# A change to a kernel

A Trainium2 kernel in Tile for eight cores. Each change is traced through the code before it is run; then its result is given, and at the end why.

## The inputs

From the reference program:

~~~python
kernel_name = 'mk_adj_ffn_d1_adj_r2_b4f3a0'
_drawn_inputs = setup_float32
def setup_float32(seed: int=0):
    np.random.seed(seed)
    _w = jnp.asarray
    def _rec_inputs():
        import jax
        import jax.numpy as jnp
        _gk = jax.random.key(0)
        x = -0.0002928 + 1 * jax.random.normal(jax.random.fold_in(_gk, 1), (3327, 256), jnp.float32)
        _a = jax.random.bernoulli(jax.random.fold_in(_gk, 2), 0.00480914, (3327, 3327))
        _af = _a.astype(jnp.float32)
        adj = _af
        return (x, adj)
    x, adj = _rec_inputs()
    def _L0_gnn_setup():
        import jax, jax.numpy as jnp
        import numpy as np
        N = 4096
        D_IN = 256
        HEADS = 8
        DPH = 256 // HEADS
        EDGE_P = 0.01
        key = jax.random.key(0)
        k1, k2, k3 = jax.random.split(key, 3)
        H = jax.random.normal(k1, (N, D_IN), dtype=jnp.float32)
        adj = (jax.random.uniform(k2, (N, N)) < EDGE_P).astype(jnp.float32)
        limit = float(np.sqrt(6.0 / (D_IN + DPH)))
        W = jax.random.uniform(k3, (HEADS, D_IN, DPH), jnp.float32, -limit, limit)
        b = jnp.zeros((HEADS, DPH), jnp.float32)
        return {'H': H, 'adj': adj, 'W': W, 'b': b}
    _L0_gnn_all = _L0_gnn_setup()
    _L0_gnn_in = {k: v for k, v in _L0_gnn_all.items() if k in ('W', 'b')}
    del _L0_gnn_all
    def _L0_ffn_setup():
        import jax, jax.numpy as jnp
        import numpy as np
        B, S, D, H, E = (4, 512, 256, 1024, 8)
        key = jax.random.key(0)
        ks = jax.random.split(key, 7)
        scale = 1.0 / np.sqrt(D)
        return {'x': jax.random.normal(ks[0], (B, S, D), dtype=jnp.float32), 'Wg': jax.random.normal(ks[1], (D, E), dtype=jnp.float32) * scale, 'bg': jnp.zeros((E,), dtype=jnp.float32), 'W1': jax.random.normal(ks[2], (E, D, H), dtype=jnp.float32) * scale, 'b1': jnp.zeros((E, H), dtype=jnp.float32), 'W2': jax.random.normal(ks[3], (E, H, D), dtype=jnp.float32) * (1.0 / np.sqrt(H)), 'b2': jnp.zeros((E, D), dtype=jnp.float32)}
    _L0_ffn_all = _L0_ffn_setup()
    _L0_ffn_in = {k: v for k, v in _L0_ffn_all.items() if k in ('Wg', 'bg', 'W1', 'b1', 'W2', 'b2')}
    del _L0_ffn_all
    return {'x': x, 'adj': adj, 'L0_gnn_W': _L0_gnn_in['W'], 'L0_gnn_b': _L0_gnn_in['b'], 'L0_ffn_Wg': _L0_ffn_in['Wg'], 'L0_ffn_bg': _L0_ffn_in['bg'], 'L0_ffn_W1': _L0_ffn_in['W1'], 'L0_ffn_b1': _L0_ffn_in['b1'], 'L0_ffn_W2': _L0_ffn_in['W2'], 'L0_ffn_b2': _L0_ffn_in['b2']}
def setup_float32(seed=0):
    import zlib
    import numpy as np
    out = dict(_drawn_inputs(seed))
    spreads = {'L0_gnn_b': (0.0, 0.403),
     'L0_ffn_bg': (0.0, 0.721),
     'L0_ffn_b1': (0.0, 0.8),
     'L0_ffn_b2': (0.0, 0.8)}
    factors = {}
    for name, (base, spread) in spreads.items():
        noise = np.random.default_rng([zlib.crc32(name.encode()), seed]).standard_normal(out[name].shape)
        drawn = base * np.exp(spread * noise) if base else spread * noise
        out[name] = jnp.asarray(drawn.astype(out[name].dtype))
    for name, factor in factors.items():
        out[name] = (out[name] * factor).astype(out[name].dtype)
    return out
def setup_inputs():
    return {k: jnp.asarray(v).astype(jnp.bfloat16) for k, v in setup_float32(0).items()}
~~~

## The kernel

This version passes the check below. Parts that the changes do not touch are left out, as marked.

~~~python
import numpy as np
import ml_dtypes
import concourse.bass as bass
import concourse.tile as tile
from concourse import mybir
from concourse.libnrt import PhysicalAddress, get_dma_mask_from_physical, logical_to_physical_core_id
F32, BF16, F16, I32 = mybir.dt.float32, mybir.dt.bfloat16, mybir.dt.float16, mybir.dt.int32
ALU = mybir.AluOpType
ACTF = mybir.ActivationFunctionType
AX = mybir.AxisListType
ET = mybir.EngineType
N, D, E, H = 3327, 256, 8, 1024
TP, NT = 104, 4
R = TP * NT
NC = 26
# ... lines 16 to 24 stand in the diff
def row_start(r):
    return r * (N - R) // 7
# ... lines 27 to 49 stand in the diff
    V, S, G, PE = nc.vector, nc.scalar, nc.gpsimd, nc.tensor
    out = outs[0]
    x, adj = ins["x"], ins["adj"]
    cb, cf = _consts()
    cb_d = nc.inline_tensor(cb, name="cb")
    cf_d = nc.inline_tensor(cf, name="cf")
    with (
        tc.sbuf_pool(name="const", bufs=1) as cp,
        tc.sbuf_pool(name="big", bufs=1) as bp,
        tc.sbuf_pool(name="work", bufs=3) as wp,
        tc.psum_pool(name="pp", bufs=1) as pp,
        tc.manual_schedule(),
    ):
        cbf = cp.tile([128, cb.shape[1]], BF16, name="cbf")
        ident = cbf[:, 0:128]
# ... lines 65 to 72 stand in the diff
            return 128 * c - (c >= 4)
        def load_x(c0, c1, eng=S):
            lo = chunk_row(c0)
            eng.dma_start(xr[:, c0:c1, :], x[lo:lo + (c1 - c0) * 128, :].rearrange("(c p) d -> p c d", p=128))
        def load_adj(c0, c1):
            lo = chunk_row(c0)
            nc.sync.dma_start_transpose(at[:, c0:c1, :], adj[bass.ds(start, R), lo:lo + (c1 - c0) * 128])
        xl = bp.tile([TP + 1, NT, D], BF16, name="xl")
        gw = cp.tile([128, 2, 8, 32], BF16, name="gw")
# ... lines 82 to 88 stand in the diff
        G.dma_start(br[80:82, :], ins["L0_gnn_b"][:, :].rearrange("h e -> (h e)").rearrange("(c p) -> c p", p=128))
# ... lines 90 to 103 stand in the diff
        S.preload_act_table_set("natural_log_exp_and_others")
        pid = nc.sync.partition_id()
        start = nc.sync.snap((pid * (N - R)) // 7, min_val=0, max_val=N - R)
        load_adj(*GROUPS[0])
        load_adj(*GROUPS[1])
        nc.sync.dma_start(cbf[:], cb_d[:, :])
        load_x(*GROUPS[3], nc.sync)
        load_gw(0)
        load_gw(1)
        load_adj(*GROUPS[2])
        nc.sync.dma_start(xl[0:TP, :, :], x[bass.ds(start, R), :].rearrange("(t p) d -> p t d", t=NT))
# ... lines 115 to 137 stand in the diff
        zt = bp.tile([128, 2, R], BF16, name="zt")
        epst = cp.tile([128, 1], F32, name="epst")
        G.memset(epst[:], EPS)
# ... lines 141 to 143 left out
        x2 = [pp.tile([TP, 2, D], F32, name=f"x2{i}") for i in range(2)]
        def misc(shape, dtype, name):
            return pp.tile(shape, dtype, name=name, tag="misc")
        wps = misc([128, 512], F32, "wps")
        for _ in range(15):
# ... lines 149 to 155 left out
        def stats(g, prev):
            c0, c1 = GROUPS[g]
            n = c1 - c0
            st = wp.tile([128, n, 6], F32, name="st", tag="st")
            mv = wp.tile([128, n, 2], F32, name="mv", tag="mv")
            for i in range(n):
# ... lines 162 to 169 stand in the diff
            rstd = rstd_of(mv[:, :, 1], n, 128, "rstd")
            nmr = wp.tile([128, n], F32, name="nmr", tag="nmr")
            return mv, rstd, nmr
        def minus(mv, rstd, nmr):
            V.scalar_tensor_tensor(nmr[:], mv[:, :, 0], -1.0, rstd[:], op0=ALU.mult, op1=ALU.mult)
        def norm(g, sts):
            mv, rstd, nmr = sts
            c0, c1 = GROUPS[g]
            for c in range(c0, c1):
                i = c - c0
                m = NE[g][i]
                if m == "A":
                    S.activation(xn[:, c, :], xr[:, c, :], ACTF.Identity,
                                 bias=nmr[:, i:i + 1], scale=rstd[:, i:i + 1])
                else:
                    (V if m == "V" else G).tensor_scalar(
                        xn[:, c, :], xr[:, c, :], mv[:, i, 0:1], rstd[:, i:i + 1],
                        op0=ALU.subtract, op1=ALU.mult)
# ... lines 188 to 194 stand in the diff
        with (
            tc.psum_pool(name="ptr", bufs=2) as ptr,
            tc.psum_pool(name="pz", bufs=1) as pz,
        ):
            zps = [pz.tile([128, R], F32, name=f"zps{k}") for k in range(2)]
            def mac(c):
                for k in range(2):
                    PE.matmul(zps[k][:], lhsT=xn[:, c, k * 128:(k + 1) * 128], rhs=at[:, c, :],
# ... lines 203 to 207 left out
            def prep_a():
# ... lines 209 to 211 left out
                for a in range(2):
                    for k in range(2):
                        PE.transpose(pr["wtp"][:, a, k * 128:(k + 1) * 128], gwf[k][:, a * 128:(a + 1) * 128], ident)
            def prep_b():
                pb = pr["cm"]
                V.tensor_scalar(nbc[:, :, 0:8], pb[:, 0:64].rearrange("p (e c) -> p e c", c=8),
                                -1.0, None, op0=ALU.mult)
                V.tensor_scalar(nbc[:, :, 8:10], pb[:, 64:80].rearrange("p (e c) -> p e c", c=2),
                                -1.0, None, op0=ALU.mult)
# ... lines 221 to 226 stand in the diff
                    PE.matmul(pr["cm"][:], lhsT=onesd, rhs=wg[:, k, :], start=(k == 0), stop=(k == 1))
                pr["xl"] = ptr.tile([128, 2, R], BF16, name="xltp", tag="tr")
                for k in range(2):
                    for t in range(NT):
                        PE.transpose(pr["xl"][:, k, t * TP:(t + 1) * TP], xl[0:TP, t, k * 128:(k + 1) * 128],
# ... lines 232 to 251 left out
            def prep_x2():
                for i in range(2):
                    PE.matmul(x2[i][:].rearrange("p t d -> p (t d)"), lhsT=ident1,
                              rhs=xl[:, 2 * i:2 * i + 2, :].rearrange("p t d -> p (t d)"), start=True, stop=False)
            def prep_lg():
                lg = misc([TP, NT, 2, E], F32, "lg")
                PE.matmul(lg[:].rearrange("p t h e -> p (t h e)"), lhsT=ones[0:1, 0:TP], rhs=zrow,
                          start=True, stop=False)
                for t in range(NT):
                    for k in range(2):
# ... lines 262 to 267 stand in the diff
                if g < NG:
                    mv = stats(g, sts.get(g - 1))
                else:
                    minus(*sts[g - 1])
                if g >= 1:
                    norm(g - 1, sts.pop(g - 1))
# ... lines 274 to 284 stand in the diff
                if g == 2:
                    prep_a()
# ... lines 287 to 293 left out
            HR = R // 2
            for h in range(2):
# ... lines 296 to 302 stand in the diff
        PT = bp.tile([128, NQ, R], BF16, name="PT")
        slB = bp.tile([128, R], F16, name="slB")
        xs = bp.tile([128, NQ, 2, 128], BF16, name="xs")
        yb = bp.tile([128, NQ, D], BF16, name="yb")
        with (
            tc.psum_pool(name="ph", bufs=2) as ph,
            tc.psum_pool(name="p1", bufs=1) as p1,
        ):
            def misc2(shape, dtype, name):
                return p1.tile(shape, dtype, name=name, tag="yt")
# ... lines 313 to 318 left out
            for t in range(NT):
                for k in range(2):
                    PE.matmul(lg[:, t, :, :], lhsT=zt[:, k, t * TP:(t + 1) * TP], rhs=gh[:, :, k, :],
                              start=False, stop=(t == NT - 1 and k == 1))
            def dummies(n):
                d = ph.tile([128, 512], F32, name="dmy", tag="hp")
                for _ in range(n):
# ... lines 326 to 332 stand in the diff
            ls = cp.tile([TP, NT, E], F32, name="ls")
            V.tensor_copy(ls[:], lg[:, :, 0, :])
            for t in range(NT):
                V.bn_aggr(mv2[:, t, :], st2[:, t, :])
            V.tensor_tensor(ls[:], ls[:], lg[:, :, 1, :], op=ALU.add)
            rstd2 = rstd_of(mv2[:, :, 1], NT, TP, "rstd2")
# ... lines 339 to 345 stand in the diff
            def xn2_of(t):
                S.activation(xn2[:, t, :], x2[t // 2][:, t % 2, :], ACTF.Identity,
                             bias=nmr2[:, t:t + 1], scale=rstd2[:, t:t + 1])
            xn2_of(0)
            xn2_of(1)
            def bct(a, p=TP):
                return a.unsqueeze(2).broadcast_to([p, NT, E])
            oh = cp.tile([TP, NT, E], F32, name="oh")
            ohb = cp.tile([TP, NT, E], BF16, name="ohb")
            fi = cp.tile([TP, NT], F32, name="fi")
            V.tensor_tensor(oh[:], l[:], bct(mx[:]), op=ALU.is_equal)
            V.tensor_tensor(oh[:], oh[:], w8v, op=ALU.mult)
            V.tensor_reduce(fi[:], oh[:], axis=AX.X, op=ALU.max)
            V.tensor_tensor(ohb[:], w8v, bct(fi[:]), op=ALU.is_equal)
            PE.matmul(cnt[0:TP, 0, :], lhsT=tri, rhs=ohb[:].rearrange("p t e -> p (t e)"), start=False, stop=False)
            for t in range(NT - 1):
                PE.matmul(rk[:, t + 1:, :], lhsT=ones[0:TP, 0:TP],
# ... lines 363 to 372 stand in the diff
            xn2_of(2)
            xn2_of(3)
            se = cp.tile([TP, NT], F32, name="se")
            sc16 = cp.tile([TP, NT], F16, name="sc16")
            scs = cp.tile([128, NQ], F32, name="scs")
            rs = cp.tile([TP, NT, E], F32, name="rs")
            rr = cp.tile([TP, NT], F32, name="rr")
            V.tensor_tensor(rs[:], rk, ohb[:], op=ALU.mult)
            V.tensor_reduce(rr[:], rs[:], axis=AX.X, op=ALU.add)
            um = cp.tile([TP, NT], F32, name="um")
            slo = cp.tile([TP, NT], F32, name="slo")
            M = E * CAP
            def one_hots(lo, hi):
                for t in range(NT):
                    V.tensor_scalar(P[:, t, lo:hi], codes[0:TP, lo:hi], rr[:, t:t + 1], None, op0=ALU.is_equal)
            one_hots(0, 128)
            V.tensor_reduce(se[:], dl[:], axis=AX.X, op=ALU.add)
            with nc.allow_low_precision(reason="score in fp16"):
                V.reciprocal(sc16[:], se[:])
            ge = cp.tile([128, E, NOV], F32, name="ge")
# ... lines 393 to 448 stand in the diff
                for k, xp in enumerate((xpa, xpb)):
                    for t in range(NT):
                        PE.matmul(xp[:], lhsT=xn2[:, t, k * 128:(k + 1) * 128], rhs=P[:, t, 0:128],
                                  start=(t == 0), stop=(t == NT - 1))
                    (S.copy if k == 0 else V.tensor_copy)(xs[:, 0, k, :], xp[:])
                one_hots(128, 256)
                one_hots(256, M)
            def counts():
                for t in range(NT):
                    PE.matmul(cnt[:, 1, 0:E], lhsT=ones[0:TP, :], rhs=ohb[:, t, :], start=(t == 0), stop=(t == NT - 1))
            def scores(q, dst):
# ... lines 460 to 524 stand in the diff
                    S.activation(yb[:, q, 0:128], yt[:, 0:128], ACTF.Copy, scale=scs[:, q:q + 1])
# ... lines 526 to 594 stand in the diff
        with tc.collective(replica_groups=[list(range(8))], shared_outs=[every[:]], sems=8) as cc:
            for arm in tc.SwitchCoreId([ET.Pool, ET.SP], n=256):
                rank = arm.logical % 8
                phys = [logical_to_physical_core_id(arm.logical - rank + r, arm.node_id_4) for r in range(8)]
                masks = [get_dma_mask_from_physical(phys[r], phys[0]) for r in range(8)]
                if rank == 0:
# ... lines 601 to 609 stand in the diff
~~~

## The check

Each version is built for the chip and then run in the instruction-level simulator with its race detector on. The run must end, and the outputs must be finite and agree with the reference within bounds. A version can fail by a data race, a semaphore race, a deadlock, NaN or inf, wrong values, a read of memory that it has not written, or a refusal by the build. The simulator fills memory that was never written with NaN and refuses most reads of bytes that still belong to an earlier tile. Tile gives a tile its slot at its first write; tiles of one tag take their slots in the order in which the code first writes them, while other ready work may be reordered; a deadlock over slots is found when the kernel is built.

## Change 1, to the kernel above

~~~diff
--- before.py
+++ after.py
@@ -16,9 +16,11 @@
 GROUPS = [(c, min(c + 4, NC)) for c in range(0, NC, 4)]
 CAP = 64
 NOV = 6
-NB = E + NOV
-NQ = NB // 2
-SLOTS = NB * CAP
+EARLY = 5
+NJ = 2 * NOV
+NQ = 7
+NL = E // 2 + NOV
+SLOTS = NQ * 2 * CAP
 FAR = 4096.0
 CODE = 512
 EPS = 1e-5
@@ -27,23 +29,23 @@
 def input_shard_spec():
     return {}
 def _consts():
-    c = np.zeros((128, 128 + TP + 128 + 128 + 32 + TP), np.float32)
+    c = np.zeros((128, 128 + TP + 128 + 128 + TP), np.float32)
     c[:, :128] = np.eye(128)
     k, m = np.meshgrid(np.arange(TP), np.arange(TP), indexing="ij")
     c[:TP, 128:128 + TP] = (k < m)
     c[:, 128 + TP:256 + TP] = 1.0
     c[:, 256 + TP:384 + TP] = 1.0 / D
-    c[:, 384 + TP:416 + TP] = np.tile(CODE * np.arange(E) - 2048, NT)
-    c[:, 416 + TP:] = np.eye(128)[:, :TP]
-    c[TP, 416 + TP:] = 1.0
+    c[:, 384 + TP:] = np.eye(128)[:, :TP]
+    c[TP, 384 + TP:] = 1.0
     w8 = np.tile(8.0 - np.arange(E), NT)
-    jr = np.repeat(np.arange(NOV), E)
+    late = np.arange(E) >= EARLY
+    jr = (np.arange(NJ)[:, None] - NOV * late[None, :]).reshape(-1)
     thr = np.tile(np.arange(1, NOV + 1) * CAP, E)
-    ex = np.tile(np.arange(E), NOV)
-    k64 = CODE * np.arange(E) - 2048 - (FAR + CAP * (E - 1))
-    f = np.concatenate([w8, jr, thr, ex, np.ones(E), k64])
+    ex = (np.arange(E)[None, :] - EARLY * (np.arange(NJ) >= NOV)[:, None]).reshape(-1)
+    k64 = CODE * np.arange(E) - 2048 - (FAR + CAP * (E - 1)) - CAP * NOV * late
+    f = np.concatenate([w8, jr, thr, ex, np.arange(E) != EARLY, k64])
     f = np.broadcast_to(f, (128, f.size))
-    f = np.concatenate([f, np.arange(128)[:, None] + 128 * np.arange(NQ)[None, :]], axis=1)
+    f = np.concatenate([f, np.arange(128)[:, None] + 128 * np.arange(NL)[None, :]], axis=1)
     return c.astype(ml_dtypes.bfloat16), np.ascontiguousarray(f.astype(np.float32))
 def kernel(tc, ins, outs):
     nc = tc.nc
@@ -65,8 +67,7 @@
         tri = cbf[0:TP, 128:128 + TP]
         ones = cbf[:, 128 + TP:256 + TP]
         onesd = cbf[:, 256 + TP:384 + TP]
-        e64row = cbf[0:1, 384 + TP:416 + TP]
-        ident1 = cbf[0:TP + 1, 416 + TP:416 + 2 * TP]
+        ident1 = cbf[0:TP + 1, 384 + TP:384 + 2 * TP]
         xr = bp.tile([128, NC, D], BF16, name="xr")
         at = bp.tile([128, NC, R], BF16, name="at")
         def chunk_row(c):
@@ -82,7 +83,7 @@
         gwf = [gw[:, k, :, :].rearrange("p h e -> p (h e)") for k in range(2)]
         br = cp.tile([82, 128], BF16, name="br")
         wg = cp.tile([128, 2, E], BF16, name="wg")
-        bg = cp.tile([TP, E], BF16, name="bg")
+        bg = cp.tile([128, E], BF16, name="bg")
         cfs = cp.tile([128, cf.shape[1]], F32, name="cfs")
         G.dma_start(br[0:64, :], ins["L0_ffn_b1"][:, :].rearrange("e (c p) -> (e c) p", p=128))
         G.dma_start(br[64:80, :], ins["L0_ffn_b2"][:, :].rearrange("e (c p) -> (e c) p", p=128))
@@ -90,14 +91,18 @@
         G.dma_start(wg[:], ins["L0_ffn_Wg"][:, :].rearrange("(k p) e -> p k e", p=128))
         G.dma_start(xl[TP:TP + 1, :, :], ins["L0_gnn_b"][:, :].rearrange("h e -> (h e)").unsqueeze(0).unsqueeze(0)
                     .broadcast_to([1, NT, D]))
-        G.dma_start(bg[:], ins["L0_ffn_bg"][:].unsqueeze(0).broadcast_to([TP, E]))
+        G.dma_start(bg[:], ins["L0_ffn_bg"][:].unsqueeze(0).broadcast_to([128, E]))
         def load_gw(k):
             nc.sync.dma_start(gw[:, k, :, :], ins["L0_gnn_W"][:, k * 128:(k + 1) * 128, :].rearrange("h p e -> p h e"))
-        w1 = bp.tile([128, E, 2, H], BF16, name="w1")
-        w2 = bp.tile([128, E, 8, D], BF16, name="w2")
-        def load_w(e):
-            nc.sync.dma_start(w1[:, e, :, :], ins["L0_ffn_W1"][e].rearrange("(k p) h -> p k h", p=128))
-            nc.sync.dma_start(w2[:, e, :, :], ins["L0_ffn_W2"][e].rearrange("(c p) d -> p c d", p=128))
+        w1 = [bp.tile([128, n, 2, H], BF16, name=f"w1{i}") for i, n in enumerate((EARLY, E - EARLY))]
+        w2 = [bp.tile([128, n, 8, D], BF16, name=f"w2{i}") for i, n in enumerate((EARLY, E - EARLY))]
+        def at_place(w, p):
+            return w[p // EARLY][:, p % EARLY]
+        pmi = cp.tile([1, 1], I32, name="pmi")
+        def load_w(p, packed):
+            e = nc.sync.snap((packed // 8 ** (7 - p)) % 8, min_val=0, max_val=7)
+            nc.sync.dma_start(at_place(w1, p), ins["L0_ffn_W1"][bass.ds(e, 1)].rearrange("o (k p) h -> p (o k) h", p=128))
+            nc.sync.dma_start(at_place(w2, p), ins["L0_ffn_W2"][bass.ds(e, 1)].rearrange("o (c p) d -> p (o c) d", p=128))
         load_x(0, 2, nc.sync)
         load_x(2, 4)
         load_x(4, 12)
@@ -115,23 +120,25 @@
         load_x(*GROUPS[4], nc.sync)
         load_adj(*GROUPS[3])
         load_x(*GROUPS[5], nc.sync)
-        load_adj(*GROUPS[4])
-        load_x(*GROUPS[6], nc.sync)
-        load_adj(*GROUPS[5])
-        nc.sync.dma_start(cfs[:], cf_d[:, :])
-        load_adj(*GROUPS[6])
-        for e in range(E):
-            load_w(e)
+        def load_rest():
+            load_adj(*GROUPS[4])
+            load_x(*GROUPS[6], nc.sync)
+            load_adj(*GROUPS[5])
+            nc.sync.dma_start(cfs[:], cf_d[:, :])
+            packed = nc.values_load(pmi[0:1, 0:1], engines=(ET.SP,), min_val=0, max_val=8 ** 8 - 1)
+            load_adj(*GROUPS[6])
+            for p in range(E):
+                load_w(p, packed)
         codes = cp.tile([128, E * CAP], F16, name="codes")
-        iota = cp.tile([128, NOV * CAP], F16, name="iota")
+        iota = cp.tile([128, NJ * CAP], F16, name="iota")
         ident16 = cp.tile([TP, TP], F16, name="ident16")
         w8v = cfs[0:TP, 0:32].rearrange("p (t e) -> p t e", e=E)
-        jrs = cfs[:, 32:80].rearrange("p (j e) -> p j e", e=E)
-        thrs = cfs[:, 80:128].rearrange("p (e i) -> p e i", i=NOV)
-        exs = cfs[:, 128:176].rearrange("p (j e) -> p j e", e=E)
-        on8 = cfs[:, 176:184]
-        k64 = cfs[0:TP, 184:192]
-        iop = cfs[:, 192:192 + NQ]
+        jrs = cfs[:, 32:128].rearrange("p (j e) -> p j e", e=E)
+        thrs = cfs[:, 128:176].rearrange("p (e i) -> p e i", i=NOV)
+        exs = cfs[:, 176:272].rearrange("p (j e) -> p j e", e=E)
+        on8 = cfs[:, 272:280]
+        k64 = cfs[:, 280:288]
+        iop = cfs[:, 288:288 + NL]
         wov1 = bp.tile([128, 4, 2, H], BF16, name="wov1")
         wov2 = bp.tile([128, 4, 8, D], BF16, name="wov2")
         xn = bp.tile([128, NC, D], BF16, name="xn")
@@ -162,8 +169,12 @@
                 V.bn_stats(st[:, i, :], xr[:, c0 + i, :])
                 if i == 1 and prev is not None:
                     minus(*prev)
+                if g >= 2:
+                    next(steps, None)
             for i in range(n):
                 V.bn_aggr(mv[:, i, :], st[:, i, :])
+                if g >= 2:
+                    next(steps, None)
             return mv
         def scales(g, mv):
             n = GROUPS[g][1] - GROUPS[g][0]
@@ -188,7 +199,21 @@
                 if c == 4:
                     V.memset(xn[0:1, c, :], 0.0)
         nbc = cp.tile([128, E, 10], F32, name="nbc")
+        nbp = cp.tile([128, E, 10], F32, name="nbp")
+        bp8 = cp.tile([128, 4, 10, E], F32, name="bp8")
         gbc = cp.tile([128, 2], F32, name="gbc")
+        ia = cp.tile([128, E, E], F32, name="ia")
+        ib = cp.tile([128, E, E], F32, name="ib")
+        G.iota(ia[:], [[1, E], [0, E]], base=0, channel_multiplier=0, allow_small_or_imprecise_dtypes=True)
+        G.iota(ib[:], [[0, E], [1, E]], base=0, channel_multiplier=0, allow_small_or_imprecise_dtypes=True)
+        r0 = cp.tile([128, E, E], F32, name="r0")
+        r1 = cp.tile([128, E, E], F32, name="r1")
+        place = cp.tile([128, E], F32, name="place")
+        op8 = cp.tile([128, E, E], F32, name="op8")
+        crow = cp.tile([1, NT * E], BF16, name="crow")
+        lrow = cp.tile([128, E], F32, name="lrow")
+        eights = cp.tile([1, E], F32, name="eights")
+        G.memset(eights[:], 8.0)
         xlt = bp.tile([128, 2, R], BF16, name="xlt")
         wgh = cp.tile([128, 2, 2, E], BF16, name="wgh")
         gh = cp.tile([128, 2, 2, E], BF16, name="gh")
@@ -221,6 +246,33 @@
                 V.tensor_copy(gbc[:], pb[:, 80:82])
                 pr["wt"] = cp.tile([128, 2, D], BF16, name="wt")
                 S.copy(pr["wt"][:], pr["wtp"][:])
+            def places():
+                b1 = bg[:].unsqueeze(1).broadcast_to([128, E, E])
+                b0 = bg[:].unsqueeze(2).broadcast_to([128, E, E])
+                r2 = cp.tile([128, E, E], F32, name="r2")
+                pm = cp.tile([1, E, E], F32, name="pm")
+                pr1 = cp.tile([1, E], F32, name="pr1")
+                pr2 = cp.tile([1, E], F32, name="pr2")
+                V.tensor_tensor(r1[:], ia[:], ib[:], op=ALU.is_gt)
+                yield V.tensor_tensor(r0[:], b1, b0, op=ALU.is_ge)
+                V.tensor_tensor(r2[:], b1, b0, op=ALU.is_gt)
+                yield V.tensor_tensor(r0[:], r0[:], r1[:], op=ALU.mult)
+                yield V.tensor_tensor(r0[:], r0[:], r2[:], op=ALU.max)
+                yield V.tensor_reduce(place[:], r0[:], axis=AX.X, op=ALU.add)
+                yield V.tensor_tensor(op8[:], ia[:], place[:].unsqueeze(1).broadcast_to([128, E, E]), op=ALU.is_equal)
+                V.tensor_scalar(crow[:].rearrange("p (t e) -> p t e", e=E),
+                                place[0:1, :].unsqueeze(1).broadcast_to([1, NT, E]),
+                                float(CODE), -2048.0, op0=ALU.mult, op1=ALU.add)
+                yield V.tensor_tensor(pm[:], op8[0:1], ib[0:1], op=ALU.mult)
+                V.tensor_scalar(lrow[:], place[:], float(CODE), CAP - 2048.0, op0=ALU.mult, op1=ALU.add)
+                yield V.tensor_reduce(pr1[:], pm[:], axis=AX.X, op=ALU.add)
+                yield V.tensor_tensor_scan(pr2[:], eights[:], pr1[:], 0.0, op0=ALU.mult, op1=ALU.add)
+                yield V.tensor_copy(pmi[:], pr2[:, E - 1:E])
+            def biases(h):
+                G.tensor_tensor(bp8[:], op8[:, 4 * h:4 * h + 4].unsqueeze(2).broadcast_to([128, 4, 10, E]),
+                                nbc[:].rearrange("p e c -> p c e").unsqueeze(1).broadcast_to([128, 4, 10, E]), op=ALU.mult)
+            def biases2(h):
+                V.tensor_reduce(nbp[:, 4 * h:4 * h + 4, :], bp8[:], axis=AX.X, op=ALU.add)
             def prep_c():
                 pr["cm"] = misc([128, E], F32, "cm")
                 for k in range(2):
@@ -262,6 +314,7 @@
                         PE.matmul(lg[:, t, :, :], lhsT=xlt[:, k, t * TP:(t + 1) * TP], rhs=wgh[:, :, k, :],
                                   start=False, stop=False)
                 return lg
+            steps = places()
             sts = {}
             NG = len(GROUPS)
             for g in range(NG + 1):
@@ -274,11 +327,19 @@
                 if g < NG:
                     sts[g] = scales(g, mv)
                 if g == 3:
+                    for _ in steps:
+                        pass
+                    load_rest()
                     prep_b()
                 if g == 4:
                     prep_d()
+                    biases(0)
                 if g == 5:
                     prep_f()
+                    biases2(0)
+                    biases(1)
+                if g == 6:
+                    biases2(1)
                 if g >= 1:
                     for c in range(*GROUPS[g - 1]):
                         mac(c)
@@ -296,7 +357,7 @@
                 V.tensor_copy(zt[:, 0, h * HR:(h + 1) * HR], zps[0][:, h * HR:(h + 1) * HR])
                 S.copy(zt[:, 1, h * HR:(h + 1) * HR], zps[1][:, h * HR:(h + 1) * HR])
         G.iota(codes[:], [[CODE, E], [1, CAP]], base=-2048, channel_multiplier=0, allow_small_or_imprecise_dtypes=True)
-        G.iota(iota[:], [[1, NOV * CAP]], base=E * CAP, channel_multiplier=0, allow_small_or_imprecise_dtypes=True)
+        G.iota(iota[:], [[1, NJ * CAP]], base=E * CAP, channel_multiplier=0, allow_small_or_imprecise_dtypes=True)
         G.tensor_copy(ident16[:], ident[0:TP, 0:TP])
         xn2 = bp.tile([TP, NT, D], BF16, name="xn2")
         P = bp.tile([TP, NT, SLOTS], BF16, name="P")
@@ -326,7 +387,7 @@
                     PE.matmul(d[:], lhsT=warm[:, 0:128], rhs=warm[:], start=True, stop=True)
             cnt = misc2([128, 2, 32], F32, "cnt")
             rk = cnt[0:TP, 0, :].rearrange("p (t e) -> p t e", e=E)
-            PE.matmul(cnt[0:TP, 0, :], lhsT=ones[0:1, 0:TP], rhs=e64row, start=True, stop=False)
+            PE.matmul(cnt[0:TP, 0, :], lhsT=ones[0:1, 0:TP], rhs=crow[:], start=True, stop=False)
             dummies(10)
             for t in range(NT):
                 V.bn_stats(st2[:, t, :], x2[t // 2][:, t % 2, :])
@@ -339,7 +400,7 @@
             l = cp.tile([TP, NT, E], F32, name="l")
             V.tensor_tensor(l[:], ls[:], rstd2[:].unsqueeze(2).broadcast_to([TP, NT, E]), op=ALU.mult)
             nmr2 = cp.tile([TP, NT], F32, name="nmr2")
-            V.tensor_tensor(l[:], l[:], bg[:].unsqueeze(1).broadcast_to([TP, NT, E]), op=ALU.add)
+            V.tensor_tensor(l[:], l[:], bg[0:TP, :].unsqueeze(1).broadcast_to([TP, NT, E]), op=ALU.add)
             V.scalar_tensor_tensor(nmr2[:], mv2[:, :, 0], -1.0, rstd2[:], op0=ALU.mult, op1=ALU.mult)
             mx = cp.tile([TP, NT], F32, name="mx")
             V.tensor_reduce(mx[:], l[:], axis=AX.X, op=ALU.max)
@@ -363,10 +424,6 @@
                           rhs=ohb[:, t:t + 1, :].broadcast_to([TP, NT - 1 - t, E]),
                           start=False, stop=(t == NT - 2))
             dummies(5)
-            lim = cp.tile([TP, NT], F32, name="lim")
-            V.tensor_scalar(lim[:], fi[:], -float(CODE), float(CODE * E - 2048 + CAP), op0=ALU.mult, op1=ALU.add)
-            lo0 = cp.tile([TP, NT], F32, name="lo0")
-            V.tensor_scalar(lo0[:], fi[:], float(CODE - CAP), 2048.0 - (CODE - CAP) * E, op0=ALU.mult, op1=ALU.add)
             dl = cp.tile([TP, NT, E], F32, name="dl")
             V.tensor_tensor(dl[:], l[:], bct(mx[:]), op=ALU.subtract)
             S.activation(dl[:], dl[:], ACTF.Exp)
@@ -393,56 +450,94 @@
             ke = cp.tile([128, E], F32, name="ke")
             ki = cp.tile([128, E], F32, name="ki")
             kx = cp.tile([128, E], F32, name="kx")
+            kp = cp.tile([128, E], F32, name="kp")
             kb = cp.tile([TP, E], F32, name="kb")
+            ct = cp.tile([128, E], F32, name="ct")
+            lm = cp.tile([TP, NT, E], F32, name="lm")
+            lim = cp.tile([TP, NT], F32, name="lim")
             shi = cp.tile([TP, NT], F32, name="shi")
             sl16 = cp.tile([TP, NT], F16, name="sl16")
-            a0 = cp.tile([128, NOV, E], F32, name="a0")
-            a1 = cp.tile([128, NOV, E], F32, name="a1")
-            bov = cp.tile([128, NOV, 10], F32, name="bov")
-            bpr = cp.tile([128, NOV, 10, E], F32, name="bpr")
-            exf = cp.tile([1, NOV], F32, name="exf")
-            exi = cp.tile([1, NOV + 1], I32, name="exi")
+            a0 = cp.tile([128, NJ, E], F32, name="a0")
+            a1 = cp.tile([128, NJ, E], F32, name="a1")
+            bov = cp.tile([128, 6, 10], F32, name="bov")
+            bpr = bp8
+            exf = cp.tile([1, NJ + 3], F32, name="exf")
+            exi = cp.tile([1, NJ + 3], I32, name="exi")
             def bj(a):
-                return a.unsqueeze(1).broadcast_to([128, NOV, E])
+                return a.unsqueeze(1).broadcast_to([128, NJ, E])
+            def block_biases(js, ks):
+                n = len(js)
+                G.tensor_tensor(bpr[:, 0:n], a0[:, js[0]:js[0] + n].unsqueeze(2).broadcast_to([128, n, 10, E]),
+                                nbp[:].rearrange("p e c -> p c e").unsqueeze(1).broadcast_to([128, n, 10, E]),
+                                op=ALU.mult)
+                return lambda: V.tensor_reduce(bov[:, ks[0]:ks[0] + n], bpr[:, 0:n], axis=AX.X, op=ALU.add)
+            def late_one_hots(q, j):
+                lo = q * 128
+                for t in range(NT):
+                    yield V.tensor_scalar(P[:, t, lo:lo + 128], iota[0:TP, j * CAP:j * CAP + 128], shi[:, t:t + 1], None,
+                                          op0=ALU.is_equal)
             def last_tables():
-                yield V.tensor_tensor(ge[:], cnt[:, 1, 0:E].unsqueeze(2).broadcast_to([128, E, NOV]), thrs,
-                                      op=ALU.is_gt)
-                yield V.tensor_reduce(ke[:], ge[:], axis=AX.X, op=ALU.add)
-                V.tensor_tensor(um[:], rr[:], lim[:], op=ALU.is_ge)
-                V.tensor_tensor(slo[:], rr[:], lo0[:], op=ALU.add)
-                yield V.tensor_tensor_scan(ki[:], on8, ke[:], 0.0, op0=ALU.mult, op1=ALU.add)
+                V.tensor_tensor(r0[:], op8[:], cnt[:, 1, 0:E].unsqueeze(1).broadcast_to([128, E, E]), op=ALU.mult)
+                yield V.tensor_tensor(lm[:], ohb[:], lrow[0:TP, :].unsqueeze(1).broadcast_to([TP, NT, E]), op=ALU.mult)
+                V.tensor_reduce(ct[:], r0[:], axis=AX.X, op=ALU.add)
+                yield V.tensor_reduce(lim[:], lm[:], axis=AX.X, op=ALU.add)
+                V.tensor_tensor(ge[:], ct[:].unsqueeze(2).broadcast_to([128, E, NOV]), thrs, op=ALU.is_gt)
+                yield V.tensor_tensor(um[:], rr[:], lim[:], op=ALU.is_ge)
+                V.tensor_reduce(ke[:], ge[:], axis=AX.X, op=ALU.add)
+                yield V.scalar_tensor_tensor(slo[:], lim[:], -0.875, rr[:], op0=ALU.mult, op1=ALU.add)
+                V.tensor_tensor_scan(ki[:], on8, ke[:], 0.0, op0=ALU.mult, op1=ALU.add)
+                yield V.tensor_scalar(slo[:], slo[:], 312.0, None, op0=ALU.add)
+                V.tensor_tensor(kx[:], ki[:], ke[:], op=ALU.subtract)
+                yield V.tensor_tensor(a1[:], jrs, bj(ki[:]), op=ALU.is_ge)
+                V.tensor_tensor(a0[:], jrs, bj(kx[:]), op=ALU.is_ge)
+                yield V.scalar_tensor_tensor(kp[:], kx[:], float(CAP), k64, op0=ALU.mult, op1=ALU.subtract)
+                V.tensor_tensor(a0[:], a0[:], a1[:], op=ALU.subtract)
+                yield V.tensor_tensor(r1[0:TP], op8[0:TP].rearrange("p a e -> p e a"),
+                                      kp[0:TP, :].unsqueeze(1).broadcast_to([TP, E, E]), op=ALU.mult)
+                bias = block_biases(range(4), range(4))
+                V.tensor_tensor(a1[0:1], a0[0:1], exs[0:1], op=ALU.mult)
+                V.tensor_scalar(exf[:, NJ + 2:NJ + 3], ki[0:1, EARLY - 1:EARLY], -4.0, 0.0, op0=ALU.add, op1=ALU.max)
+                V.tensor_copy(exf[:, NJ:NJ + 1], ki[0:1, EARLY - 1:EARLY])
+                yield V.tensor_reduce(kb[:], r1[0:TP], axis=AX.X, op=ALU.add)
+                V.tensor_reduce(exf[:, 0:NJ], a1[0:1], axis=AX.X, op=ALU.add)
+                V.tensor_copy(exf[:, NJ + 1:NJ + 2], ki[0:1, E - 1:E])
+                V.tensor_tensor(exf[:, NJ + 2:NJ + 3], exf[:, NJ + 2:NJ + 3], ki[0:1, E - 1:E], op=ALU.add)
+                yield V.tensor_tensor(rs[:], ohb[:], kb[:].unsqueeze(1).broadcast_to([TP, NT, E]), op=ALU.mult)
+                V.tensor_copy(exi[:], exf[:])
+                yield V.tensor_reduce(shi[:], rs[:], axis=AX.X, op=ALU.add)
                 V.scalar_tensor_tensor(slo[:], um[:], FAR, slo[:], op0=ALU.mult, op1=ALU.add)
-                yield V.tensor_tensor(kx[:], ki[:], ke[:], op=ALU.subtract)
-                V.tensor_tensor(a1[:], jrs, bj(ki[:]), op=ALU.is_ge)
-                yield V.tensor_tensor(a0[:], jrs, bj(kx[:]), op=ALU.is_ge)
-                V.scalar_tensor_tensor(kb[:], kx[0:TP, :], float(CAP), k64, op0=ALU.mult, op1=ALU.subtract)
-                V.tensor_copy(exi[:, NOV:NOV + 1], ki[0:1, E - 1:E])
-                yield V.tensor_tensor(a0[:], a0[:], a1[:], op=ALU.subtract)
-                V.tensor_tensor(rs[:], ohb[:], kb[:].unsqueeze(1).broadcast_to([TP, NT, E]), op=ALU.mult)
-                G.tensor_tensor(bpr[:], a0[:].unsqueeze(2).broadcast_to([128, NOV, 10, E]),
-                                nbc[:].rearrange("p e c -> p c e").unsqueeze(1).broadcast_to([128, NOV, 10, E]),
-                                op=ALU.mult)
-                yield V.tensor_tensor(a1[0:1], a0[0:1], exs[0:1], op=ALU.mult)
-                V.tensor_reduce(shi[:], rs[:], axis=AX.X, op=ALU.add)
-                yield V.tensor_reduce(exf[:], a1[0:1], axis=AX.X, op=ALU.add)
-                V.tensor_tensor(shi[:], shi[:], rr[:], op=ALU.add)
-                yield V.tensor_copy(exi[:, 0:NOV], exf[:])
-                V.scalar_tensor_tensor(shi[:], um[:], -FAR, shi[:], op0=ALU.mult, op1=ALU.add)
-                yield V.tensor_tensor(sl16[:], slo[:], shi[:], op=ALU.min)
+                yield V.tensor_tensor(shi[:], shi[:], rr[:], op=ALU.add)
+                yield V.scalar_tensor_tensor(shi[:], um[:], -FAR, shi[:], op0=ALU.mult, op1=ALU.add)
+                V.tensor_tensor(sl16[:], slo[:], shi[:], op=ALU.min)
+                yield from late_one_hots(4, 0)
+                yield bias()
                 broadcast_slots()
-                for t in range(NT):
-                    yield V.tensor_scalar(P[:, t, M:], iota[0:TP, :], shi[:, t:t + 1], None, op0=ALU.is_equal)
-                yield V.tensor_reduce(bov[:], bpr[:], axis=AX.X, op=ALU.add)
-                for q in range(NQ - 1):
-                    yield unsort_table(q)
+                yield from late_one_hots(5, 2)
+                for q in (0, 1, 2, 4, 3, 5):
+                    yield unsort_table(q, q)
             def broadcast_slots():
                 sp = misc2([128, R], F32, "sp")
                 for t in range(NT):
                     PE.matmul(sp[:, t * TP:(t + 1) * TP], lhsT=sl16[:, t:t + 1].broadcast_to([TP, 128]),
                               rhs=ident16[:], start=True, stop=True)
                 S.copy(slB[:], sp[:])
-            def unsort_table(q):
-                V.tensor_scalar(PT[:, q, :], slB[:], iop[:, q:q + 1], None, op0=ALU.is_equal)
+            def unsort_table(q, ql):
+                V.tensor_scalar(PT[:, q, :], slB[:], iop[:, ql:ql + 1], None, op0=ALU.is_equal)
+            held = {}
+            TILES = {
+                "xp": lambda: p1.tile([128, 2 * 128 + 1], F32, name="xp", tag="xp"),
+                "hp0": lambda: ph.tile([128, 8, CAP], F32, name="hp", tag="hp"),
+                "hp1": lambda: ph.tile([128, 8, CAP], F32, name="hp", tag="hp"),
+                "ht0": lambda: wp.tile([128, 8, CAP + 1], BF16, name="ht", tag="ht"),
+                "ht1": lambda: wp.tile([128, 8, CAP + 1], BF16, name="ht", tag="ht"),
+                "yp0": lambda: p1.tile([128, 2, CAP + 1], F32, name="yp", tag="yp"),
+                "yp1": lambda: misc([128, 2, CAP + 1], F32, "yp1"),
+                "ysq": lambda: wp.tile([128, 2, 128], BF16, name="ysq", tag="ysq"),
+                "c1": lambda: wp.tile([128, 2], F32, name="c1", tag="c1"),
+                "yt": lambda: p1.tile([128, D], BF16, name="yt", tag="yt"),
+            }
+            def tile_of(key):
+                return held[key] if held else TILES[key]()
             def sort_first():
                 xpa = p1.tile([128, 128], F32, name="xpa", tag="xp")
                 xpb = p1.tile([128, 128], F32, name="xpb", tag="yp")
@@ -460,65 +555,61 @@
                 for t in range(NT):
                     PE.matmul(dst, lhsT=P[:, t, q * 128:(q + 1) * 128], rhs=sc16[:, t:t + 1],
                               start=(t == 0), stop=(t == NT - 1))
-                S.copy(scs[:, q:q + 1], dst)
             def sort(q):
-                xp = p1.tile([128, 2 * 128 + 1], F32, name="xp", tag="xp")
+                xp = tile_of("xp")
                 for k in range(2):
                     for t in range(NT):
                         PE.matmul(xp[:, k * 128:(k + 1) * 128], lhsT=xn2[:, t, k * 128:(k + 1) * 128],
                                   rhs=P[:, t, q * 128:(q + 1) * 128], start=(t == 0), stop=(t == NT - 1))
+                scores(q, xp[:, 256:257])
                 S.copy(xs[:, q, :, :].rearrange("p k s -> p (k s)"), xp[:, 0:256])
-                scores(q, xp[:, 256:257])
+                S.copy(scs[:, q:q + 1], xp[:, 256:257])
+            def stage1(k, ex, lst):
+                V.tensor_copy(wov1[:, k % 4, :, :], w1[lst][:, bass.ds(ex, 1)].rearrange("p o k h -> p (o k) h"))
+            def stage2(k, ex, lst):
+                (V if k % 2 == 0 else G).tensor_copy(
+                    wov2[:, k % 4, :, :], w2[lst][:, bass.ds(ex, 1)].rearrange("p o c d -> p (o c) d"))
+            def main_block(p):
+                return p // 2, p % 2, at_place(w1, p), at_place(w2, p), nbp[:, p, :]
+            def late_block(k):
+                return 4 + k // 2, k % 2, wov1[:, k % 4], wov2[:, k % 4], bov[:, k, :]
             hts, yss = {}, {}
-            exv = []
-            def stage1(j):
-                V.tensor_copy(wov1[:, j % 4, :, :], w1[:, bass.ds(exv[j], 1)].rearrange("p o k h -> p (o k) h"))
-            def stage2(j):
-                (V if j % 2 == 0 else G).tensor_copy(
-                    wov2[:, j % 4, :, :], w2[:, bass.ds(exv[j], 1)].rearrange("p o c d -> p (o c) d"))
-            def weights(b):
-                if b < E:
-                    return w1[:, b], w2[:, b], nbc[:, b, :]
-                return wov1[:, (b - E) % 4], wov2[:, (b - E) % 4], bov[:, b - E, :]
-            def ffn1(b):
-                w1e, _, nb = weights(b)
-                q, i = divmod(b, 2)
-                hp = ph.tile([128, 8, CAP], F32, name="hp", tag="hp")
-                ht = wp.tile([128, 8, CAP + 1], BF16, name="ht", tag="ht")
-                hts[b] = ht
-                for k, c in ([(k, c) for k in range(2) for c in range(8)] if b == 0 else
+            def ffn1(blk, first=False):
+                q, i, w1e, _, nb = blk
+                hp = tile_of(f"hp{i}")
+                ht = tile_of(f"ht{i}")
+                hts[q, i] = ht
+                for k, c in ([(k, c) for k in range(2) for c in range(8)] if first else
                              [(k, c) for c in range(8) for k in range(2)]):
-                        PE.matmul(hp[:, c, :], lhsT=w1e[:, k, c * 128:(c + 1) * 128],
-                                  rhs=xs[:, q, k, i * CAP:(i + 1) * CAP],
-                                  start=(k == 0 and (b > 0 or c == 0)), stop=(k == 1 and (b > 0 or c == 7)))
+                    PE.matmul(hp[:, c, :], lhsT=w1e[:, k, c * 128:(c + 1) * 128],
+                              rhs=xs[:, q, k, i * CAP:(i + 1) * CAP],
+                              start=(k == 0 and (c == 0 or not first)), stop=(k == 1 and (c == 7 or not first)))
                 G.tensor_scalar(ht[:, :, CAP], nb[:, 0:8], -1.0, None, op0=ALU.mult)
                 V.tensor_tensor(ht[:, :, 0:CAP], hp[:], nb[:, 0:8].unsqueeze(2).broadcast_to([128, 8, CAP]),
                                 op=ALU.max)
-            def ffn2(b, quick=False):
-                _, w2e, nb = weights(b)
-                q, i = divmod(b, 2)
-                ht = hts.pop(b)
-                yp = (misc([128, 2, CAP + 1], F32, "yp1") if i else
-                      p1.tile([128, 2, CAP + 1], F32, name="yp", tag="yp"))
+            def ffn2(blk, quick=False):
+                q, i, _, w2e, nb = blk
+                ht = hts.pop((q, i))
+                yp = tile_of(f"yp{i}")
                 for d in range(2):
                     for c in range(8):
                         PE.matmul(yp[:, d, :], lhsT=w2e[:, c, d * 128:(d + 1) * 128], rhs=ht[:, c, :],
                                   start=(c == 0), stop=(c == 7))
-                c1 = wp.tile([128, 2], F32, name="c1", tag="c1")
                 if i == 0:
-                    yss[q] = wp.tile([128, 2, 128], BF16, name="ysq", tag="ysq")
+                    yss[q] = tile_of("ysq")
                 if quick:
                     for d in range(2):
                         V.tensor_scalar(yss[q][:, d, i * CAP:(i + 1) * CAP], yp[:, d, 0:CAP], yp[:, d, CAP:CAP + 1],
                                         nb[:, 8 + d:9 + d], op0=ALU.add, op1=ALU.subtract)
                     return
+                c1 = tile_of("c1")
                 V.tensor_tensor(c1[:], yp[:, :, CAP], nb[:, 8:10], op=ALU.subtract)
                 for d in range(2):
                     S.activation(yss[q][:, d, i * CAP:(i + 1) * CAP], yp[:, d, 0:CAP], ACTF.Identity,
                                  bias=c1[:, d:d + 1])
             def back(q, quick=False):
                 ysq = yss.pop(q)
-                yt = p1.tile([128, D], BF16, name="yt", tag="yt")
+                yt = tile_of("yt")
                 for d in range(2):
                     PE.transpose(yt[:, d * 128:(d + 1) * 128], ysq[:, d, :], ident)
                 if quick:
@@ -526,69 +617,89 @@
                     V.tensor_scalar(yb[:, q, 128:256], yt[:, 128:256], scs[:, q:q + 1], None, op0=ALU.mult)
                 else:
                     S.activation(yb[:, q, :], yt[:], ACTF.Copy, scale=scs[:, q:q + 1])
-            def unsort(q):
+            def unsort(q, stop=False):
                 for t in range(NT):
                     PE.matmul(x2[t // 2][:, t % 2, :], lhsT=PT[:, q, t * TP:(t + 1) * TP], rhs=yb[:, q, :],
-                              start=False, stop=(q >= NQ - 2 and t % 2 == 1), skip_group_check=True)
-            NB0, NQ0 = NB - 2, NQ - 1
-            LAG = 7
-            FILL = [1, 3, 3, 3, 4, 3, 5] + [1] * 8
+                              start=False, stop=(stop and t % 2 == 1), skip_group_check=True)
+            WHY = "a sum over the places of one-hot row times place number"
+            def late_pair(lst, j):
+                _, ex = nc.values_load_multi_w_load_instructions(
+                    exi[0:1, lst * NOV + j:lst * NOV + j + 2], engines=(ET.DVE, ET.Pool), min_val=0,
+                    max_val=(EARLY, E - EARLY)[lst] - 1, skip_runtime_bounds_check_because=WHY)
+                for i in range(2):
+                    stage1(4 + i, ex[i], lst)
+                    stage2(4 + i, ex[i], lst)
+                jj = lst * NOV + j
+                bias = block_biases(range(jj, jj + 2), range(4, 6))
+                bias()
+                for _ in late_one_hots(6, jj):
+                    pass
+                unsort_table(6, 4 + jj // 2)
+                sort(6)
+                ffn1(late_block(4))
+                ffn1(late_block(5))
+                ffn2(late_block(4))
+                ffn2(late_block(5))
+                back(6)
+                unsort(6)
+            ORDER = [main_block(p) for p in range(6)] + [late_block(0), late_block(1), main_block(6),
+                                                         late_block(2), late_block(3), main_block(7)]
+            SORT = {0: 1, 2: 2, 4: 3, 5: 4, 7: 5}
+            BACK = {3: 0, 5: 1, 7: 2, 9: 4}
+            UNSORT = {7: 0, 8: 1, 9: 2, 11: 4}
+            FILL = [1, 4, 4, 5, 5, 4, 3] + [1] * 8
             sort_first()
             fill = last_tables()
-            def registers():
-                _, v = nc.values_load_multi_w_load_instructions(
-                    exi[0:1, 0:NOV], engines=(ET.DVE, ET.Pool), min_val=0, max_val=E - 1,
-                    skip_runtime_bounds_check_because="a sum over the experts of one-hot row times expert number")
-                exv.extend(v)
-                return nc.values_load(exi[0:1, NOV:NOV + 1], engines=(ET.PE, ET.DVE, ET.Activation, ET.Pool),
-                                      min_val=0, max_val=NOV)
-            for b in range(NB0):
-                ffn1(b)
-                if b == 0:
+            ALLE = (ET.PE, ET.DVE, ET.Activation, ET.Pool)
+            for n, blk in enumerate(ORDER):
+                ffn1(blk, first=(n == 0))
+                if n == 0:
                     counts()
-                    scores(0, p1.tile([128, 1], F32, name="sp0", tag="yp")[:])
-                if b % 2 == 0 and b // 2 + 1 < NQ0:
-                    sort(b // 2 + 1)
-                if b >= 1:
-                    ffn2(b - 1)
-                for _ in range(FILL[b]):
+                    sp0 = p1.tile([128, 1], F32, name="sp0", tag="yp")
+                    scores(0, sp0[:])
+                    S.copy(scs[:, 0:1], sp0[:])
+                if n == 4:
+                    _, exa = nc.values_load_multi_w_load_instructions(
+                        exi[0:1, 0:4], engines=(ET.DVE, ET.Pool), min_val=0, max_val=EARLY - 1,
+                        skip_runtime_bounds_check_because=WHY)
+                    extra = nc.values_load(exi[0:1, NJ + 2:NJ + 3], engines=ALLE, min_val=0, max_val=2 * NOV)
+                if n in SORT:
+                    sort(SORT[n])
+                if n >= 1:
+                    ffn2(ORDER[n - 1])
+                for _ in range(FILL[n]):
                     next(fill, None)
-                if b == 5:
-                    nov = registers()
-                if b == E - 1:
-                    stage1(0)
-                    stage1(1)
-                    stage2(1)
-                    stage2(0)
-                if E <= b <= E + 1:
-                    stage1(b - E + 2)
-                    stage2(b - E + 2)
-                if b >= 3 and b % 2 == 1:
-                    back((b - 3) // 2)
-                if LAG <= b < NB0 - 1:
-                    unsort(b - LAG)
+                if n in (5, 8):
+                    k = 0 if n == 5 else 2
+                    for kk in (k, k + 1):
+                        stage1(kk, exa[kk], 0)
+                    for kk in (k + 1, k):
+                        stage2(kk, exa[kk], 0)
+                if n in BACK:
+                    back(BACK[n])
+                if n in UNSORT:
+                    unsort(UNSORT[n])
             for _ in fill:
                 pass
-            ffn2(NB0 - 1, quick=True)
-            unsort(NQ0 - 2)
-            with tc.If(nov > NOV - 2):
-                for j in (NOV - 2, NOV - 1):
-                    stage1(j)
-                    stage2(j)
-                unsort_table(NQ - 1)
-                sort(NQ - 1)
-                for b in (NB - 2, NB - 1):
-                    ffn1(b)
-                for b in (NB - 2, NB - 1):
-                    ffn2(b)
-                back(NQ - 1)
-                unsort(NQ - 1)
-            back(NQ0 - 1, quick=True)
-            unsort(NQ0 - 1)
+            back(5)
+            ffn2(ORDER[-1], quick=True)
+            unsort(5)
+            held.update({key: make() for key, make in TILES.items()})
+            with tc.If(extra > 0):
+                na = nc.values_load(exi[0:1, NJ:NJ + 1], engines=ALLE, min_val=0, max_val=NOV)
+                nb = nc.values_load(exi[0:1, NJ + 1:NJ + 2], engines=ALLE, min_val=0, max_val=NOV)
+                with tc.If(na > 4):
+                    late_pair(0, 4)
+                for j in (0, 2, 4):
+                    with tc.If(nb > j):
+                        late_pair(1, j)
+            held.clear()
+            back(3, quick=True)
+            unsort(3, stop=True)
             fin = bp.tile([TP, NT * D], BF16, name="fin")
             S.copy(fin[:, 0:2 * D], x2[0][:].rearrange("p t d -> p (t d)"))
             V.tensor_copy(fin[:, 2 * D:], x2[1][:].rearrange("p t d -> p (t d)"))
-        every = bp.tile([TP, 8, NT * D], BF16, name="every")
+        every = bp.tile([TP, 7, NT * D], BF16, name="every")
         def store(r, src):
             nc.sync.dma_start(out[row_start(r):row_start(r) + R, :].rearrange("(t p) d -> p t d", t=NT),
                               src.rearrange("p (t d) -> p t d", t=NT))
@@ -601,9 +712,9 @@
                     store(0, fin[:])
                     cc.wait_entry_barrier(synchronizes=[every[:]])
                     for r in range(1, 8):
-                        cc.wait_inc(cc.sems[r], masks[r].bit_count(), acquire=[every[:, r, :]])
-                        store(r, every[:, r, :])
+                        cc.wait_inc(cc.sems[r], masks[r].bit_count(), acquire=[every[:, r - 1, :]])
+                        store(r, every[:, r - 1, :])
                 else:
                     to = PhysicalAddress.from_phys(phys[0], node_id=arm.node_id_4)
-                    cc.remote_dma(every[:, rank, :], fin[:], remote_sem=cc.sems[rank], pid=to.pnc,
+                    cc.remote_dma(every[:, rank - 1, :], fin[:], remote_sem=cc.sems[rank], pid=to.pnc,
                                   routing_id=to.rid, dma_engine_mask=masks[rank])
~~~

### Trace

1. Hunks in order.
- Constants: `NQ = 7`, `SLOTS` still 896, `e64row` dropped, the `cfs` columns relaid.
- `bg` gets 128 rows; `w1`/`w2` become two tiles each (5 and 3 experts); `pmi` is new; the weight DMAs take register offsets.
- The late SP loads move into `load_rest()`.
- `stats` steps a generator, `places()`; `biases` fills `nbp` through `bp8`.
- `crow` replaces `e64row`; `lo0` goes.
- `last_tables` is rewritten with `NJ = 12`; `held` tiles are added.
- The block order is new, with nested `tc.If`.
- `every` shrinks to 7 rows.

2. `cfs` layout: w8 32, jr 96, thr 48, ex 96, on8 8, k64 8 and iop 10 sum to 298. The slices 0:32, 32:128, 128:176, 176:272, 272:280, 280:288 and 288:298 agree with that.

3. Is `place` a permutation? `b1[a,b]=bg[b]`, `b0[a,b]=bg[a]`, and `r1` is a>b. After mult and max, entry [a,b] is 1 when b's bias is larger, or is equal with a smaller index. The row sum is the rank, with ties broken. `op8[a,e]` is (a == place[e]), and `pr1[a]` is the expert at place a. The scan gives 8*state + digit. Its largest value, 8**8-1 = 16777215, lies below 2^24, where the Trainium skill puts the exactness limit of VectorE's fp32 arithmetic. `packed // 8 ** (7 - p) % 8` then takes digit p, most significant first, which matches the scan.

4. Can SP wait on VectorE in a cycle? `pmi` needs `bg` (a Pool DMA), the iotas, `eights` (Pool) and VectorE work up to `stats(3)`. That work reads x groups 0 to 3; `load_x(*GROUPS[3], nc.sync)` is issued before `load_rest`. At g=3 the line `for _ in steps: pass` precedes `load_rest()`, so `pmi` is written before its load in program order. Inside `load_rest`, adj 4, x 6, adj 5 and `cfs` go ahead of the wait. First uses are later: adj 4 by `mac` at g=5, x 6 by `stats(6)`, weights at `ffn1`. No edge runs back.

5. Biases. `nbc` is written by `prep_b` at g=3. `biases(0)` comes at g=4, its reduce at g=5 ahead of `biases(1)`, and the last reduce at g=6. Half h reads `op8[:, 4*h:4*h+4]` against nbc transposed to [10,E]; the sum over E gives the bias of each place. Pool touches SBUF only, and `bp8` is rewritten after the reduce that reads it, an order Tile tracks.

6. Rank arithmetic. `crow` holds 512p-2048, multiples of 512, exact in bf16. So rr = rank+512p-2048 and lim = 512p-1984. `slo = rr - 0.875*lim + 312` = rank+64p, the main slot. For late slots, kp = 64kx-512p+2048+4096+448+384late. With -FAR when `um` is set, shi = 512+(rank-64)+64kx+384late. The largest iota value is 512+767 = 1279, exact in fp16. `min` picks the valid slot, because the other one carries FAR.

7. Late blocks. `on8` is 0 at place 5, so `ki` restarts there. `a0-a1` marks j in [kx,ki), or j-6 for late places. With 416 tokens at most six blocks overflow per list, so the lists stay in 0:6 and 6:12. `ex` gives local indices 0..4 and 0..2, within `max_val`. All 15 `exf` columns (0:12, 12, 13, 14) are written before `exi` is copied.

8. `kb`: `r1[0:TP]` views op8 as [e,a] times kp[a] and sums over a, which maps back to experts for `ohb`. Shapes agree at [104,8,8]. The reused `r0` takes `cnt` as its only PSUM input, which is legal.

9. Generator against consumers. Yields: 13 up to the FAR correction of `shi`; one-hots of q=4 are 14 to 17; bias 18; `broadcast_slots` and q=5 one-hots 19 to 22; tables 23 to 28. FILL cumulates to 1, 5, 9, 14, 19, 23, 26, 27, 28.
- The `exi` load at n=4 follows 14 steps; `exi` was copied in step 11.
- sort(4) at n=5 follows 19; it needs 17.
- sort(5) at n=7 follows 26; it needs 22.
- late0 at n=6 has its bias (18) and its staging (n=5); late2 at n=9 was staged at n=8.
- The first unsort, at n=7, needs step 23, done at n=5; unsort(4) at n=11 needs 26, done at n=6.

10. Tag "yt", one slot: `cnt` is last read in step 1 at n=0, then back(0) takes the slot at n=3, `sp` at n=4, back(1) at n=5. Each earlier reader is already in the code, so no deadlock over this slot. PSUM banks: x2 2, misc 1, hp 2, and yt, xp, yp 3, total 8.

11. `ysq`, three slots: first writes run q0, q1, q2, q4, q3, q5, then the held tile. Could the held tile collide with q3, still live until `back(3, quick=True)`? Q4 was read by back(4) at n=9, so a slot other than q3's is free. `hp0`/`hp1` need both hp slots, and main7's hp has been consumed. After `held.clear()` the new yt follows the held yt in code order.

12. Nested Ifs. `late_pair` writes P columns 768:896, xs, scs, PT, yb at index 6 and bov 4:6 before reading them. Each held tile is fully written inside each call, ht column 64 included. Table indices `4 + jj//2` are 6 to 9 for jj 4, 6, 8, 10; slot 768 equals 6*128. `extra` covers exactly na>4 or nb>0. An untaken branch leaves only unread bytes.

13. PSUM sums: in `sort` the score group starts after the two x groups have stopped. A `first_mm` clears written-bits rather than data, as the Trainium skill states, so finished columns survive. In `unsort` every matmul has `start=False` into x2, which no later start touches.

14. Space. Large tiles: xr 13312, at 21632, xl 2048, weights 65536, wov 32768, xn 13312, zt and xlt 3328, PT 5824, slB 832, xs and yb 7168, xn2 2048, P 7168, fin 2048, every 14336; sum 191360. Printed constants come to about 14592 and work tiles to about 5472, total 211424. The Trainium skill gives about 208 KiB usable, 212992 bytes. The remaining 1568 must hold tiles in omitted lines, such as `warm`; the margin is thin and cannot be closed from the print. Growth over the passing version is about 1.3 KB, after 2048 saved on `every`.

15. `every`: rank r writes index r-1, and core 0 waits and stores index r-1, for r 1 to 7. Consistent.

16. No certain fault was found. Space is the main residual risk, followed by Tile's handling of held tiles first written in nested Ifs. The riskiest new access is the register-offset weight load; `for _ in steps: pass` before `load_rest()` closes it. The forecast is a pass.

Verdict before the run: it passes the check (chance of passing: 73 in 100).

### Result

The version passed the check.

## Why change 1 passed

A near version deadlocked:

~~~text
concourse.bass_interp.DeadlockException: Deadlock detected!
Tile ysq_1457 (needed by I-1340, BassTileConditionalBlock from kernel.py::673) is waiting for a slot of tag 'ysq' (without tag= or offset=, a tile's tag is its name) of pool 'work' (bufs=3); only 1 of that tag's slots is held (by ysq_1213), but this control-flow block can't start until as many are free as its body uses.
If the tiles on a line above must be live at the same time, raise bufs= for their tag or give some of them another tag.
Core 0, ins I-1864, InstMatmult from kernel.py::600 deadlocked waiting for instruction I-1732, InstMatmult from kernel.py::600 to start in instruction I-1864
[cut]
~~~

From that version to this one (the hunks that bear on the fault; 5 others are left out):

~~~diff
--- before.py
+++ after.py
@@ -524,4 +524,19 @@
             def unsort_table(q, ql):
                 V.tensor_scalar(PT[:, q, :], slB[:], iop[:, ql:ql + 1], None, op0=ALU.is_equal)
+            held = {}
+            TILES = {
+                "xp": lambda: p1.tile([128, 2 * 128 + 1], F32, name="xp", tag="xp"),
+                "hp0": lambda: ph.tile([128, 8, CAP], F32, name="hp", tag="hp"),
+                "hp1": lambda: ph.tile([128, 8, CAP], F32, name="hp", tag="hp"),
+                "ht0": lambda: wp.tile([128, 8, CAP + 1], BF16, name="ht", tag="ht"),
+                "ht1": lambda: wp.tile([128, 8, CAP + 1], BF16, name="ht", tag="ht"),
+                "yp0": lambda: p1.tile([128, 2, CAP + 1], F32, name="yp", tag="yp"),
+                "yp1": lambda: misc([128, 2, CAP + 1], F32, "yp1"),
+                "ysq": lambda: wp.tile([128, 2, 128], BF16, name="ysq", tag="ysq"),
+                "c1": lambda: wp.tile([128, 2], F32, name="c1", tag="c1"),
+                "yt": lambda: p1.tile([128, D], BF16, name="yt", tag="yt"),
+            }
+            def tile_of(key):
+                return held[key] if held else TILES[key]()
             def sort_first():
                 xpa = p1.tile([128, 128], F32, name="xpa", tag="xp")
@@ -583,5 +597,5 @@
                                   start=(c == 0), stop=(c == 7))
                 if i == 0:
-                    yss[q] = wp.tile([128, 2, 128], BF16, name="ysq", tag="ysq")
+                    yss[q] = tile_of("ysq")
                 if quick:
                     for d in range(2):
@@ -671,4 +685,5 @@
             ffn2(ORDER[-1], quick=True)
             unsort(5)
+            held.update({key: make() for key, make in TILES.items()})
             with tc.If(extra > 0):
                 na = nc.values_load(exi[0:1, NJ:NJ + 1], engines=ALLE, min_val=0, max_val=NOV)
@@ -679,4 +694,5 @@
                     with tc.If(nb > j):
                         late_pair(1, j)
+            held.clear()
             back(3, quick=True)
             unsort(3, stop=True)
~~~

The easiest place to break is the block behind `with tc.If(extra > 0):`. When it is reached, `back(3, quick=True)` still stands after it, so the `ysq` of q = 3 is live and one of the three `ysq` slots of `wp` is taken.

The near version created a new `ysq` in each `ffn2` with i = 0, through `yss[q] = wp.tile([128, 2, 128], BF16, name="ysq", tag="ysq")`. Its block holds four `late_pair` bodies, each under its own `If`. The rule comes from the message: the block "can't start until as many are free as its body uses". One slot was held, by `ysq_1213` (q = 3's, the one that `back(3, quick=True)` has still to read), so two were free and the body needed more. The slot holder is released by `back(3)`, which comes after the block, so the wait cannot end. The message prints no demand; three or more is inferred.

Here `held.update({key: make() for key, make in TILES.items()})` makes one tile per key before the block, and `tile_of` hands that same tile to every `late_pair`. The block then asks for one `ysq` beside q = 3's. `held.clear()` restores fresh tiles for `back(3, quick=True)`.

Builder deadlocks leave no program, so nothing reached a chip.

The trace in hindsight. Step 11 decided it: it asked whether the held `ysq` could meet q = 3's live one and found a free slot. Recounted, first writes run q0, q1, q2, q4, q3, q5 over three slots, and q4's reader `back(4)` is at n = 9. It did not state the block rule that the near version's message prints, so it saw why one held tile fits but not why fresh tiles per `late_pair` would not.

The pass settles step 14's open margin (1568 bytes by its estimate, with left-out lines) and step 16's doubt about held tiles first written in nested Ifs, for the build. Other overflow counts than the test's are not run.

To carry over. When a conditional body repeats a helper that creates pool tiles, count the slots of each tag that the body asks for against those still held by tiles whose last reader stands after the block.
